# A change to a kernel

A Trainium2 kernel in Tile for eight cores. Each change is traced through the code before it is run; then its result is given, and at the end why.

## The reference

~~~python
import numpy as np
import jax
import jax.numpy as jnp
def _softmax(x, axis=-1):
    return jax.nn.softmax(x, axis=axis)
def _gelu(x):
    return jax.nn.gelu(x, approximate=True)
def _silu(x):
    return jax.nn.silu(x)
def _sigmoid(x):
    return jax.nn.sigmoid(x)
def _layernorm(x, axis=-1, eps=1e-05):
    m = jnp.mean(x, axis=axis, keepdims=True)
    v = jnp.var(x, axis=axis, keepdims=True)
    return (x - m) / jnp.sqrt(v + eps)
def _scatter_add(tgt, idx, src, axis=0):
    return tgt.at[idx].add(src)
def _segment_sum(src, seg, n):
    return jax.ops.segment_sum(src, seg, n)
kernel_name = 'mk_xattn_ffn_d1_seqx_r4_336b1c'
def setup_float32(seed: int=0):
    np.random.seed(seed)
    _w = jnp.asarray
    def _rec_inputs():
        import jax
        import jax.numpy as jnp
        _rk = jax.random.key(0)
        x = -0.0002928 + 1 * jax.random.normal(jax.random.fold_in(_rk, 1), (8, 256, 256), jnp.float32)
        _lenS = 256 - jax.random.randint(jax.random.fold_in(_rk, 7), (8,), 0, max(1, 256 // 4) + 1, jnp.int32)
        _lenS2 = 256 - jax.random.randint(jax.random.fold_in(_rk, 8), (8,), 0, max(1, 256 // 4) + 1, jnp.int32)
        _ctx_1024P = jax.random.normal(jax.random.fold_in(_rk, 11), (8, 16, 256), jnp.float32)
        _ctx_1024c = jax.random.dirichlet(jax.random.fold_in(_rk, 511), 0.3 * jnp.ones((16,), jnp.float32), (8, 256))
        _ctx_1024t = jnp.einsum('bsk,bkd->bsd', _ctx_1024c, _ctx_1024P)
        _ctx_1024t = _ctx_1024t * jax.lax.rsqrt(jnp.mean(jnp.square(_ctx_1024t)) + 1e-12) * 0.953939
        ctx_1024 = -1.39393e-06 + 0.999914 * (_ctx_1024t + 0.3 * jax.random.normal(jax.random.fold_in(_rk, 611), (8, 256, 256), jnp.float32))
        return (x, ctx_1024)
    x, ctx_1024 = _rec_inputs()
    def _L0_xattn_setup():
        import jax, jax.numpy as jnp
        import numpy as np
        E_PHI = 256
        E_F = 256
        HID = 256
        N_HEADS = 16
        HEAD_DIM = HID // N_HEADS
        key = jax.random.key(0)
        ks = jax.random.split(key, 9)
        B, S = (2, 512)
        s = 0.02
        return {'q': jax.random.normal(ks[0], (B, S, E_PHI), jnp.float32), 'k': jax.random.normal(ks[1], (B, S, E_PHI), jnp.float32), 'v': jax.random.normal(ks[2], (B, S, E_F), jnp.float32), 'W_q': jax.random.normal(ks[3], (E_PHI, HID), jnp.float32) * s, 'W_k': jax.random.normal(ks[4], (E_PHI, HID), jnp.float32) * s, 'W_v': jax.random.normal(ks[5], (E_F, HID), jnp.float32) * s, 'b_v': jax.random.normal(ks[6], (HID,), jnp.float32) * s, 'W_o': jax.random.normal(ks[7], (HID, E_F), jnp.float32) * s, 'b_o': jax.random.normal(ks[8], (E_F,), jnp.float32) * s}
    _L0_xattn_all = _L0_xattn_setup()
    _L0_xattn_in = {k: v for k, v in _L0_xattn_all.items() if k in ('W_q', 'W_k', 'W_v', 'b_v', 'W_o', 'b_o')}
    del _L0_xattn_all
    def _L0_ffn_setup():
        import jax, jax.numpy as jnp
        import numpy as np
        E = 8
        K = 2
        CAP_FACTOR = 1.0
        key = jax.random.key(0)
        k0, k1, k2, k3 = jax.random.split(key, 4)
        B, S, M, H = (4, 512, 256, 1024)
        x = jax.random.normal(k0, (B, S, M), jnp.float32)
        wg = jax.random.normal(k1, (M, E), jnp.float32) * 0.02
        w1 = jax.random.normal(k2, (E, M, H), jnp.float32) * 0.02
        b1 = jnp.zeros((E, H), jnp.float32)
        w2 = jax.random.normal(k3, (E, H, M), jnp.float32) * 0.02
        b2 = jnp.zeros((E, M), jnp.float32)
        return {'x': x, 'wg': wg, 'w1': w1, 'b1': b1, 'w2': w2, 'b2': b2}
    _L0_ffn_all = _L0_ffn_setup()
    _L0_ffn_in = {k: v for k, v in _L0_ffn_all.items() if k in ('wg', 'w1', 'b1', 'w2', 'b2')}
    del _L0_ffn_all
    return {'x': x, 'ctx_1024': ctx_1024, 'L0_xattn_W_q': _L0_xattn_in['W_q'], 'L0_xattn_W_k': _L0_xattn_in['W_k'], 'L0_xattn_W_v': _L0_xattn_in['W_v'], 'L0_xattn_b_v': _L0_xattn_in['b_v'], 'L0_xattn_W_o': _L0_xattn_in['W_o'], 'L0_xattn_b_o': _L0_xattn_in['b_o'], 'L0_ffn_wg': _L0_ffn_in['wg'], 'L0_ffn_w1': _L0_ffn_in['w1'], 'L0_ffn_b1': _L0_ffn_in['b1'], 'L0_ffn_w2': _L0_ffn_in['w2'], 'L0_ffn_b2': _L0_ffn_in['b2']}
def reference_float32(x, ctx_1024, L0_xattn_W_q, L0_xattn_W_k, L0_xattn_W_v, L0_xattn_b_v, L0_xattn_W_o, L0_xattn_b_o, L0_ffn_wg, L0_ffn_w1, L0_ffn_b1, L0_ffn_w2, L0_ffn_b2):
    import jax
    import jax.numpy as jnp
    def _L0_xattn_ref(q, k, v, W_q, W_k, W_v, b_v, W_o, b_o):
        import jax, jax.numpy as jnp
        import numpy as np
        E_PHI = 256
        E_F = 256
        HID = 256
        N_HEADS = 16
        HEAD_DIM = HID // N_HEADS
        B, S, _ = q.shape
        qh = (q @ W_q).reshape(B, S, N_HEADS, HEAD_DIM)
        kh = (k @ W_k).reshape(B, S, N_HEADS, HEAD_DIM)
        vh = (v @ W_v + b_v).reshape(B, S, N_HEADS, HEAD_DIM)
        scale = 1.0 / jnp.sqrt(jnp.float32(HEAD_DIM))
        scores = jnp.einsum('bihd,bjhd->bhij', qh, kh) * scale
        i = jnp.arange(S)[:, None]
        j = jnp.arange(S)[None, :]
        keep = (j < i) | (i == 0) & (j == 0)
        scores = jnp.where(keep, scores, jnp.float32(-jnp.inf))
        probs = jax.nn.softmax(scores, axis=-1)
        attn = jnp.einsum('bhij,bjhd->bihd', probs, vh).reshape(B, S, HID)
        return attn @ W_o + b_o
    def _L0_ffn_ref(x, wg, w1, b1, w2, b2):
        import jax, jax.numpy as jnp
        import numpy as np
        E = 8
        K = 2
        CAP_FACTOR = 1.0
        B, S, M = x.shape
        N = B * S
        capacity = int(CAP_FACTOR * K * N // E)
        xt = x.reshape(N, M)
        logits = xt @ wg
        scores = jax.nn.softmax(logits, axis=-1)
        topv, topi = jax.lax.top_k(scores, K)
        topv = topv / jnp.sum(topv, axis=-1, keepdims=True)
        masks = jax.nn.one_hot(topi.T, E, dtype=jnp.int32)
        flat = masks.reshape(K * N, E)
        locs = jnp.cumsum(flat, axis=0) - 1
        pos = jnp.sum(locs * flat, axis=-1).reshape(K, N).T
        valid = pos < capacity
        gate = topv * valid.astype(topv.dtype)
        pos_c = jnp.where(valid, pos, 0)
        xk = xt[:, None, :] * valid[..., None].astype(xt.dtype)
        disp = jnp.zeros((E, capacity, M), xt.dtype)
        disp = disp.at[topi, pos_c].add(xk)
        h = jax.nn.relu(jnp.einsum('ecm,emh->ech', disp, w1) + b1[:, None, :])
        y = jnp.einsum('ech,ehm->ecm', h, w2) + b2[:, None, :]
        out = jnp.sum(gate[..., None] * y[topi, pos_c], axis=1)
        return out.reshape(B, S, M)
    x = x + _L0_xattn_ref(_layernorm(x, axis=-1), ctx_1024, ctx_1024, L0_xattn_W_q, L0_xattn_W_k, L0_xattn_W_v, L0_xattn_b_v, L0_xattn_W_o, L0_xattn_b_o)
    x = x + _L0_ffn_ref(_layernorm(x, axis=-1), L0_ffn_wg, L0_ffn_w1, L0_ffn_b1, L0_ffn_w2, L0_ffn_b2)
    return x
_drawn_inputs = setup_float32
def setup_float32(seed=0):
    import zlib
    import numpy as np
    out = dict(_drawn_inputs(seed))
    spreads = {'L0_ffn_b1': (0.0, 0.1), 'L0_ffn_b2': (0.0, 0.1)}
    factors = {'L0_xattn_W_q': 7.937, 'L0_xattn_W_k': 7.055, 'L0_xattn_b_v': 4.772}
    for name, (base, spread) in spreads.items():
        noise = np.random.default_rng([zlib.crc32(name.encode()), seed]).standard_normal(out[name].shape)
        drawn = base * np.exp(spread * noise) if base else spread * noise
        out[name] = jnp.asarray(drawn.astype(out[name].dtype))
    for name, factor in factors.items():
        out[name] = (out[name] * factor).astype(out[name].dtype)
    return out
def setup_inputs():
    return {k: jnp.asarray(v).astype(jnp.bfloat16) for k, v in setup_float32(0).items()}
def reference(**inputs):
    out = reference_float32(**{k: v.astype(jnp.float32) for k, v in inputs.items()})
    return jax.tree.map(lambda v: v.astype(jnp.bfloat16), out)
~~~

## The kernel

This version passes the check below. Lines that stand in the diff are not repeated here, as marked.

~~~python
import contextlib
import numpy as np
import ml_dtypes
import concourse.bass as bass
from concourse import mybir
BF = mybir.dt.bfloat16
F32 = mybir.dt.float32
I32 = mybir.dt.int32
U32 = mybir.dt.uint32
ET = mybir.EngineType
ALU = mybir.AluOpType
ACT = mybir.ActivationFunctionType
AX = mybir.AxisListType
R8 = ("core_a", "core_b", "hbm")
NEG = -1.0e30
C_ID, C_ON, C_KR, A_END = 0, 128, 256, 258
C_N0, C_N1, C_T0, C_T1, M_END = 0, 128, 256, 384, 512
C_US, C_IO, C_E8, C_END = 0, 128, 640, 648
def input_shard_spec():
    return {"x": (R8, None, None), "ctx_1024": (R8, None, None)}
def _tables():
    p = np.arange(128)[:, None]
    f = np.arange(128)[None, :]
    a = np.zeros((128, A_END), np.float32)
    a[:, C_ID:C_ID + 128] = p == f
    a[:, C_KR] = -(p[:, 0] % 32 == 16).astype(np.float32)
    a[:, C_ON:C_ON + 128] = 1.0
    m = np.zeros((128, M_END), np.float32)
    c = np.zeros((128, C_END), np.float32)
    strict = np.where(f < p, 0.0, NEG)
    first = strict.copy()
    first[0, 0] = 0.0
    m[:, C_N0:C_N0 + 128] = first
    m[:, C_N1:C_N1 + 128] = strict
    m[:, C_T0:C_T0 + 128] = first.T
    m[:, C_T1:C_T1 + 128] = strict.T
    c[:, C_US:C_US + 128] = p < f
    c[:, C_IO:C_IO + 512] = np.arange(512)[None, :] - 256.0
    c[:, C_E8:C_E8 + 8] = np.arange(8)[None, :]
    rank = np.zeros((8, 128, 8), np.float32)
    for r in range(8):
        rank[r, :, :r] = 1.0
    bf = ml_dtypes.bfloat16
    return a.astype(bf), m.astype(bf), c.astype(bf), rank
def kernel(tc, ins, outs):
    nc = tc.nc
    out = outs[0]
    V, S, G, T = nc.vector, nc.scalar, nc.gpsimd, nc.tensor
    atab, mtab, ctab, rtab = _tables()
    atab = nc.inline_tensor(atab, "atab")
    mtab = nc.inline_tensor(mtab, "mtab")
    ctab = nc.inline_tensor(ctab, "ctab")
    rtab = nc.inline_tensor(rtab, "rtab")
    with contextlib.ExitStack() as es:
        cp = es.enter_context(tc.tile_pool(name="consts", bufs=1))
# ... lines 56 to 63 stand in the diff
            return ps.tile(list(shape), dt, tag="e", bufs=2, name=name)
        def one(name, shape=(128, 512), dt=F32):
            return ps.tile(list(shape), dt, tag="q", bufs=2, name=name)
        S.preload_act_table_set("natural_log_exp_and_others")
        x_sb = ap.tile([128, 2, 256], BF, name="x_sb")
        c_sb = ap.tile([128, 2, 256], BF, name="c_sb")
        cta = cp.tile([128, A_END], BF, name="cta")
        mt = cp.tile([128, M_END], BF, name="mt")
        ct = cp.tile([128, C_END], BF, name="ct")
        wraw = {n: wp.tile([128, 2, 256], BF, name="w" + n) for n in "qkvo"}
        ld = lambda n: ins["L0_xattn_W_" + n][:, :].rearrange("(k p) f -> p k f", p=128)
# ... lines 75 to 81 stand in the diff
        nc.sync.dma_start(out=cta[:], in_=atab[:, :])
        nc.sync.dma_start(out=wraw["q"][:], in_=ld("q"))
        nc.sync.dma_start(out=wraw["k"][:], in_=ld("k"))
        nc.sync.dma_start(out=mt[:], in_=mtab[:, :])
        nc.sync.dma_start(out=wraw["v"][:], in_=ld("v"))
# ... lines 87 to 96 stand in the diff
            b = wp.tile([128, 8, 256], BF, name=f"w2_{e}")
            nc.sync.dma_start(out=a[:], in_=ins["L0_ffn_w1"][e].rearrange("(k p) h -> p k h", p=128))
            nc.sync.dma_start(out=b[:], in_=ins["L0_ffn_w2"][e].rearrange("(k p) h -> p k h", p=128))
            w1.append(a)
            w2.append(b)
        pid = nc.sync.partition_id()
        nc.sync.dma_start(out=rt[:], in_=rtab[bass.ds(pid, 1), :, :].rearrange("o p r -> (o p) r"))
        ident = cta[:, C_ID:C_ID + 128]
        ones = cta[:, C_ON:C_ON + 128]
        ustrict = ct[:, C_US:C_US + 128]
        zz = cp.tile([128, 512], BF, name="zz")
        wqp = wp.tile([128, 2, 16, 32], BF, name="wqp")
        wkp = wp.tile([128, 2, 16, 32], BF, name="wkp")
        krow = cp.tile([128, 1], F32, name="krow")
        eps = cp.tile([128, 1], F32, name="eps")
        mpad = ap.tile([128, 2, 16, 32], BF, name="mpad")
        va = ap.tile([128, 2, 16, 17], BF, name="va")
        xn = ap.tile([128, 2, 256], BF, name="xn")
        cT = ap.tile([128, 2, 256], BF, name="cT")
        xT = ap.tile([128, 2, 256], BF, name="xT")
        kb = ap.tile([128, 4, 256], BF, name="kb")
        qb = ap.tile([128, 4, 256], BF, name="qb")
# ... lines 119 to 129 stand in the diff
        rden = ap.tile([128, 2, 16], F32, name="rden")
# ... lines 131 to 142 stand in the diff
            return mt[:, c:c + 128].unsqueeze(1).to_broadcast([128, 4, 128])
        def transp_t(w, src, t):
            for k in range(2):
                T.transpose(w[:, k, :], src[:, t, k * 128:(k + 1) * 128], ident)
# ... lines 147 to 152 stand in the diff
        dummy(5)
        mv1 = tp.tile([128, 2, 2], F32, name="mv1")
        for t in range(2):
            st = tp.tile([128, 6], F32, name=f"st1{t}", tag="st")
            V.bn_stats(out=st[:], in_=x_sb[:, t, :])
            V.bn_aggr(out=mv1[:, t, :], in_=st[:])
        rs1 = tp.tile([128, 2], F32, name="rs1")
        S.activation(out=rs1[:], in_=mv1[:, :, 1], func=ACT.Ln, bias=eps[:])
        S.activation(out=rs1[:], in_=rs1[:], func=ACT.Exp, scale=-0.5)
        cps_ = [ex(f"tpc{t}", (128, 2, 128), BF) for t in range(2)]
        for t in range(2):
            transp_t(cps_[t], c_sb, t)
        dummy(2)
        vcopy(cT[:, :, 0:128], cps_[0][:])
        scopy(cT[:, :, 128:256], cps_[1][:])
        V.tensor_copy(out=krow[:], in_=cta[:, C_KR:C_KR + 1])
        for t in range(2):
            V.tensor_scalar(out=xn[:, t, :], in0=x_sb[:, t, :], scalar1=mv1[:, t, 0:1], scalar2=rs1[:, t:t + 1], op0=ALU.subtract, op1=ALU.mult)
        V.tensor_scalar(out=wqp[:, :, :, 0:16], in0=wraw["q"][:].rearrange("p k (h c) -> p k h c", c=16), scalar1=0.25, scalar2=None, op0=ALU.mult)
        V.tensor_copy(out=wkp[:, :, :, 0:16], in_=wraw["k"][:].rearrange("p k (h c) -> p k h c", c=16))
        xps_ = [ex(f"tpx{t}", (128, 2, 128), BF) for t in range(2)]
        for t in range(2):
            transp_t(xps_[t], xn, t)
            (scopy if t else vcopy)(xT[:, :, t * 128:(t + 1) * 128], xps_[t][:])
        qps = [one(f"qps{i}", (128, 2, 256)) for i in range(2)]
        kps = [big(f"kps{i}") for i in range(2)]
        for q in range(4):
            for k in range(2):
                T.matmul(kps[q // 2][:, (q % 2) * 256:(q % 2 + 1) * 256], lhsT=wkp[:, k, 4 * q:4 * q + 4, :].rearrange("p h c -> p (h c)"), rhs=cT[:, k, :], start=(k == 0), stop=(k == 1))
        for q in range(4):
            for k in range(2):
                T.matmul(qps[q // 2][:, q % 2, :], lhsT=wqp[:, k, 4 * q:4 * q + 4, :].rearrange("p h c -> p (h c)"), rhs=xT[:, k, :], start=(k == 0 and q % 2 == 0), stop=(k == 1), skip_group_check=True)
        for hf in range(2):
            S.activation(out=kb[:, 2 * hf:2 * hf + 2, :].rearrange("p q t -> p (q t)"), in_=kps[hf][:], func=ACT.Identity, bias=krow[:])
        V.tensor_copy(out=qb[:, 0:2, :], in_=qps[0][:])
        S.copy(out=qb[:, 2:4, :], in_=qps[1][:])
        def vproj():
            vps = ex("vps", (128, 2, 256))
            for t in range(2):
                T.matmul(vps[:, t], lhsT=ones[0:1, :], rhs=brow[:, 0, :], start=True, stop=False)
                for k in range(2):
                    T.matmul(vps[:, t], lhsT=cT[:, k, t * 128:(t + 1) * 128], rhs=wraw["v"][:, k, :], start=False, stop=(k == 1))
            S.copy(out=va[:, :, :, 0:16], in_=vps[:].rearrange("p t (h c) -> p t h c", c=16))
        def pair(tiles, lhs, rhs, jp, mask):
            for q in range(4):
                for j2 in range(2):
                    P = slice(64 * jp + 32 * j2, 64 * jp + 32 * j2 + 32)
                    T.matmul(tiles[j2][:, q * 128:(q + 1) * 128], lhsT=lhs(P, q), rhs=rhs(P, q), start=(q == 0 or mask is None), stop=(mask is None), skip_group_check=True)
            if mask is not None:
                for j2 in range(2):
                    T.matmul(tiles[j2][:], lhsT=ident, rhs=mask4(mask), start=False, stop=True, skip_group_check=True)
            return [w[:].rearrange("p (q i) -> p q i", q=4) for w in tiles]
        def sunit(nm, t, jt, jp, mask):
            return pair([big(f"{nm}{jp}{j2}") for j2 in range(2)], lambda P, q: qb[P, q, t * 128:(t + 1) * 128], lambda P, q: kb[P, q, jt * 128:(jt + 1) * 128], jp, mask)
        def tunit(blk, kt, t, jp, mask, al):
            us = pair([al(f"t{blk}{jp}{j2}") for j2 in range(2)], lambda P, q: kb[P, q, kt * 128:(kt + 1) * 128], lambda P, q: qb2[P, q, t * 128:(t + 1) * 128], jp, mask)
            for j2 in range(2):
                S.activation(out=pT[:, blk].rearrange("p (q j) i -> p j q i", j=4)[:, 2 * jp + j2], in_=us[j2], func=ACT.Exp)
        mx4 = mpad[:].rearrange("p t (q j) c -> p t j q c", j=4)
        def addmax(t, jp, eng):
            P = slice(64 * jp, 64 * jp + 64)
            for q in range(4):
                T.matmul(qps[q // 2][P, q % 2, t * 128:(t + 1) * 128], lhsT=mpad[:, t, 4 * q + 2 * jp:4 * q + 2 * jp + 2, :].rearrange("p h c -> p (h c)"), rhs=ident, start=False, stop=True, skip_group_check=True)
            for i in range(2):
                eng(qb2[P, 2 * i:2 * i + 2, t * 128:(t + 1) * 128], qps[i][P, :, t * 128:(t + 1) * 128])
        def rmax(dst, u):
            V.tensor_reduce(out=dst, in_=u, axis=AX.X, op=ALU.max)
        def s0(jp):
            return sunit("s0_", 0, 0, jp, C_N0)
        def s1(jt, jp):
            return sunit(f"s1{jt}_", 1, jt, jp, C_N1 if jt else None)
        def max0(jp, us):
            for j2 in range(2):
                rmax(mx4[:, 0, 2 * jp + j2, :, 16], us[j2])
        def max1(jt, jp, us):
            for j2 in range(2):
                rmax(mtmp[:, jp, jt, j2], us[j2])
        def both1(jp):
            V.tensor_tensor(out=mx4[:, 1, 2 * jp:2 * jp + 2, :, 16], in0=mtmp[:, jp, 0], in1=mtmp[:, jp, 1], op=ALU.max)
        def t0(jp, al):
            tunit(0, 0, 0, jp, C_T0, al)
        def t1(jp, al):
            tunit(1, 0, 1, jp, None, al)
        def t2(jp, al):
            tunit(2, 1, 1, jp, C_T1, al)
        def small_setup():
            wsum = big("wsum", (128, 8))
            for k in range(2):
                T.matmul(wsum[:], lhsT=ones, rhs=wg[:, k, :], start=(k == 0), stop=(k == 1))
# ... lines 242 to 250 stand in the diff
        u = s0(0)
        max0(0, u)
        vproj()
        u = s1(1, 0)
        max1(1, 0, u)
        both1(0)
        addmax(0, 0, scopy)
        u = s0(1)
        max0(1, u)
        t0(0, ex)
        addmax(1, 0, scopy)
        u = s1(0, 1)
        max1(0, 1, u)
        t1(0, ex)
        u = s1(1, 1)
        max1(1, 1, u)
        both1(1)
        addmax(0, 1, scopy)
        t2(0, ex)
        t0(1, big)
        addmax(1, 1, vcopy)
# ... lines 272 to 288 stand in the diff
            V.tensor_tensor(out=at[:, t].rearrange("p (h c) -> p h c", c=16), in0=av4[:, :, 0:16], in1=rden[:, t, :].unsqueeze(2).to_broadcast([128, 16, 16]), op=ALU.mult)
        def attT(t):
            w = ex(f"tpa{t}", (128, 2, 128), BF)
# ... lines 292 to 318 stand in the diff
            V.bn_stats(out=st[:], in_=ow[t][:, 0])
# ... lines 320 to 343 stand in the diff
        cum = ap.tile([128, 2, 2, 8], BF, name="cum")
        idf = ap.tile([128, 2, 2], F32, name="idf")
# ... lines 346 to 400 stand in the diff
        with tc.collective(replica_groups=[list(range(8))], shared_outs=[call[:]], sems=1) as cc:
            (recv,) = cc.sems
            inc = cc.remote_dma_broadcast_einops(call[:], cnt[:], remote_sem=recv, repeat="R p f -> S p R f")
            cc.wait_inc(recv, inc, acquire=[call[:]])
        df = ap.tile([128, 2], F32, name="df")
        rr = ap.tile([128, 2, 2], F32, name="rr")
        g1 = ap.tile([128, 2, 2], F32, name="g1")
        prod = ap.tile([128, 2, 2, 2, 8], F32, name="prod")
        ro = ap.tile([128, 2, 8], F32, name="ro")
        slot = ap.tile([128, 2, 2, 2], F32, name="slot")
        cw = ap.tile([128, 8, 16], F32, name="cw")
        gk = ap.tile([128, 2, 2], F32, name="gk")
        gm = ap.tile([128, 2, 2, 512], BF, name="gm")
        gte = ap.tile([128, 2, 8], BF, name="gte")
        gTe = ap.tile([8, 2, 128], BF, name="gTe")
        G.tensor_tensor(out=df[:], in0=mx[:, :, 1], in1=mx[:, :, 0], op=ALU.subtract)
        G.tensor_tensor(out=df[:], in0=df[:], in1=rs2[:], op=ALU.mult)
        G.tensor_tensor(out=ro[:], in0=lsel[:], in1=offc[:, 0:8].unsqueeze(1).to_broadcast([128, 2, 8]), op=ALU.add)
        G.tensor_tensor(out=prod[:, 0], in0=msk[:], in1=ro[:].unsqueeze(1).to_broadcast([128, 2, 2, 8]), op=ALU.mult)
        def addtree(z, n):
            while n > 1:
                n //= 2
                G.tensor_tensor(out=z(0, n), in0=z(0, n), in1=z(n, 2 * n), op=ALU.add)
        addtree(lambda a, b: prod[:, 0, :, :, a:b], 8)
        G.tensor_tensor(out=cw[:], in0=call[:], in1=rt[:].unsqueeze(2).to_broadcast([128, 8, 16]), op=ALU.mult)
        G.tensor_tensor(out=cw[:, :, 8:16], in0=cw[:, :, 8:16], in1=call[:, :, 0:8], op=ALU.add)
        addtree(lambda a, b: cw[:, a:b], 8)
        G.tensor_tensor(out=prod[:, 1], in0=lp[:], in1=cw[:, 0].rearrange("p (k e) -> p k e", k=2).unsqueeze(2).to_broadcast([128, 2, 2, 8]), op=ALU.add)
        G.tensor_tensor(out=prod[:, 1], in0=prod[:, 1], in1=msk[:], op=ALU.mult)
        addtree(lambda a, b: prod[:, 1, :, :, a:b], 8)
        G.tensor_scalar(out=gk[:], in0=prod[:, 1, :, :, 0], scalar1=512.0, scalar2=None, op0=ALU.is_lt)
        def gates():
            S.activation(out=rr[:, 1, :], in_=df[:], func=ACT.Exp)
            V.tensor_scalar(out=rr[:, 0, :], in0=rr[:, 1, :], scalar1=1.0, scalar2=None, op0=ALU.add)
            V.reciprocal(out=g1[:, 0, :], in_=rr[:, 0, :])
            V.tensor_tensor(out=g1[:, 1, :], in0=g1[:, 0, :], in1=rr[:, 1, :], op=ALU.mult)
            G.tensor_tensor(out=gk[:], in0=gk[:], in1=g1[:], op=ALU.mult)
            G.tensor_tensor(out=prod[:, 1], in0=msk[:], in1=gk[:].unsqueeze(3).to_broadcast([128, 2, 2, 8]), op=ALU.mult)
            G.tensor_tensor(out=gte[:], in0=prod[:, 1, 0], in1=prod[:, 1, 1], op=ALU.add)
        def gmat(t, k):
            V.tensor_scalar(out=gm[:, t, k, :], in0=ct[:, C_IO:C_IO + 512], scalar1=prod[:, 0, k, t, 0:1], scalar2=gk[:, k, t:t + 1], op0=ALU.is_equal, op1=ALU.mult)
            if k:
# ... lines 443 to 449 stand in the diff
            d = bank(f"d{e}", "d", 2)
# ... lines 451 to 479 stand in the diff
            for st in range(4):
                T.transpose(gp[:, st, t * 128:(t + 1) * 128], gm[:, t, 0, st * 128:(st + 1) * 128], ident)
        dispatch(0)
# ... lines 483 to 490 stand in the diff
            if e + 3 < 8:
                dispatch(e + 3)
            if e + 5 < 8:
                onehot(e + 5)
            if e == 1:
                gates()
            if 3 <= e < 7:
                gmat((e - 3) // 2, (e - 3) % 2)
            if e + 1 < 8:
                layer1(e + 1)
            layer2(e)
        gp = bank("gp", "d", 2, (128, 4, 256), BF)
        gtrans(0)
        gtrans(1)
        vcopy(gT[:], gp[:])
        gtp = bank("gtp", "h", 4, (8, 2, 128), BF)
        for t in range(2):
            T.transpose(gtp[:, t, :], gte[:, t, :], ident)
        scopy(gTe[:], gtp[:])
        ysl = ap.tile([128, 4, 256], BF, name="ysl")
        for st in range(4):
            yp = bank(f"yp{st}", "h", 4, (128, 256), BF)
            for m in range(2):
                T.transpose(yp[:, m * 128:(m + 1) * 128], yT[:, m, st * 128:(st + 1) * 128], ident)
            (scopy if st % 2 else vcopy)(ysl[:, st], yp[:])
        fin = [ap.tile([128, 256], BF, name=f"fin{t}") for t in range(2)]
        every = [ap.tile([128, 8, 256], BF, name=f"every{t}") for t in range(2)]
        for t in range(2):
            comb = bank(f"comb{t}", "d", 2, (128, 256))
            T.matmul(comb[:], lhsT=gTe[:, t, :], rhs=b2sb[:], start=True, stop=False)
            for st in range(4):
                T.matmul(comb[:], lhsT=gT[:, st, t * 128:(t + 1) * 128], rhs=ysl[:, st], start=False, stop=(st == 3))
            V.tensor_tensor(out=fin[t][:], in0=comb[:], in1=acc[:, t], op=ALU.add)
        sched.__exit__(None, None, None)
        with tc.collective(replica_groups=[list(range(8))], shared_outs=[every[0][:], every[1][:]], sems=2) as cc:
            incs = [cc.remote_dma_broadcast_einops(every[t][:], fin[t][:], remote_sem=cc.sems[t], repeat="R p f -> S p R f") for t in range(2)]
            for t in range(2):
                cc.wait_inc(cc.sems[t], incs[t], acquire=[every[t][:]])
        for t in range(2):
            for h in range(2):
                (nc.sync if h else nc.scalar).dma_start(out=out[4 * h:4 * h + 4, t * 128:(t + 1) * 128, :].rearrange("r p d -> p r d"), in_=every[t][:, 4 * h:4 * h + 4])
~~~

## The check

Each version is built for the chip and then run in the instruction-level simulator with its race detector on. The run must end, and the outputs must be finite and agree with the reference within bounds. A version can fail by a data race, a semaphore race, a deadlock, NaN or inf, wrong values, a read of memory that it has not written, or a refusal by the build. The simulator fills memory that was never written with NaN and refuses most reads of bytes that still belong to an earlier tile. Tile gives a tile its slot at its first write; tiles of one tag take their slots in the order in which the code first writes them, while other ready work may be reordered; a deadlock over slots is found when the kernel is built.

## Change 1, to the kernel above

~~~diff
--- before.py
+++ after.py
@@ -56,8 +56,7 @@
         wp = es.enter_context(tc.tile_pool(name="weights", bufs=1))
         ap = es.enter_context(tc.tile_pool(name="acts", bufs=1))
         tp = es.enter_context(tc.tile_pool(name="tmp", bufs=2))
-        ps1 = contextlib.ExitStack()
-        ps = ps1.enter_context(tc.tile_pool(name="ps", bufs=1, space=bass.MemoryType.PSUM))
+        ps = es.enter_context(tc.tile_pool(name="ps", bufs=1, space=bass.MemoryType.PSUM))
         def big(name, shape=(128, 512), dt=F32):
             return ps.tile(list(shape), dt, tag="w", bufs=4, name=name)
         def ex(name, shape=(128, 512), dt=F32):
@@ -75,7 +74,8 @@
         rt = cp.tile([128, 8], F32, name="rt")
         brow = cp.tile([1, 2, 256], BF, name="brow")
         wg = wp.tile([128, 2, 8], BF, name="wg")
-        b1raw = cp.tile([64, 128], BF, name="b1raw")
+        b1p = cp.tile([128, 128], BF, name="b1p")
+        boT = cp.tile([128, 2], BF, name="boT")
         b2sb = cp.tile([8, 256], BF, name="b2sb")
         nc.sync.dma_start(out=x_sb[:], in_=ins["x"][0].rearrange("(a p) d -> p a d", p=128))
         nc.scalar.dma_start(out=c_sb[:], in_=ins["ctx_1024"][0].rearrange("(a p) d -> p a d", p=128))
@@ -87,10 +87,11 @@
         nc.sync.dma_start(out=brow[:, 0, :], in_=ins["L0_xattn_b_v"][:].unsqueeze(0))
         nc.sync.dma_start(out=brow[:, 1, :], in_=ins["L0_xattn_b_o"][:].unsqueeze(0))
         nc.sync.dma_start(out=wg[:], in_=ins["L0_ffn_wg"][:, :].rearrange("(k p) e -> p k e", p=128))
-        nc.sync.dma_start(out=b1raw[:], in_=ins["L0_ffn_b1"][:, :].rearrange("e (t p) -> (e t) p", p=128))
         nc.sync.dma_start(out=wraw["o"][:], in_=ld("o"))
+        nc.sync.dma_start(out=boT[:], in_=ins["L0_xattn_b_o"][:].rearrange("(k p) -> p k", p=128))
         nc.sync.dma_start(out=ct[:], in_=ctab[:, :])
         nc.sync.dma_start(out=b2sb[:], in_=ins["L0_ffn_b2"][:, :])
+        nc.sync.dma_start(out=b1p[0:64, :], in_=ins["L0_ffn_b1"][:, :].rearrange("e (t p) -> (e t) p", p=128))
         w1, w2 = [], []
         for e in range(8):
             a = wp.tile([128, 2, 1024], BF, name=f"w1_{e}")
@@ -119,11 +120,13 @@
         qb2 = ap.tile([128, 4, 256], BF, name="qb2")
         pT = ap.tile([128, 3, 16, 128], BF, name="pT")
         mtmp = ap.tile([128, 2, 2, 2, 4], F32, name="mtmp")
-        b1T = cp.tile([128, 64], F32, name="b1T")
+        crow = cp.tile([1, 16], F32, name="crow")
+        xrT = ap.tile([128, 2, 256], BF, name="xrT")
+        woT = wp.tile([128, 2, 256], BF, name="woT")
+        wgo = wp.tile([128, 2, 2, 8], BF, name="wgo")
         wgc = wp.tile([128, 2, 8], F32, name="wgc")
         wgh = wp.tile([128, 2, 2, 8], BF, name="wgh")
         acc = ap.tile([128, 2, 256], F32, name="acc")
-        accT = ap.tile([128, 2, 256], BF, name="accT")
         x2 = ap.tile([128, 2, 256], BF, name="x2")
         at = ap.tile([128, 2, 256], BF, name="at")
         aT = ap.tile([128, 2, 256], BF, name="aT")
@@ -131,12 +134,16 @@
         mx = ap.tile([128, 2, 8], F32, name="mx")
         idx = ap.tile([128, 2, 8], U32, name="idx")
         rs2 = ap.tile([128, 2], F32, name="rs2")
+        nmr = ap.tile([128, 2], F32, name="nmr")
         V.memset(zz[:], 0.0)
         V.memset(wqp[:], 0.0)
         V.memset(eps[:], 1e-5)
         G.memset(wkp[:], 0.0)
         G.memset(mpad[:], 0.0)
         G.memset(va[:, :, :, 16:17], 1.0)
+        G.memset(b1p[64:128, :], 0.0)
+        G.memset(crow[:, 0:8], 1.0)
+        G.memset(crow[:, 8:16], 0.0)
         vcopy = lambda o, i: V.tensor_copy(out=o, in_=i)
         scopy = lambda o, i: S.copy(out=o, in_=i)
         def mask4(c):
@@ -147,6 +154,12 @@
         sched = tc.manual_schedule(engines={ET.PE, ET.DVE, ET.Activation})
         sched.__enter__()
         warm = big("warm")
+        creg = {}
+        for eng, et in ((T, ET.PE), (S, ET.Activation), (V, ET.DVE)):
+            for v in (1, 2, 256):
+                r = nc.alloc_register(et, f"c{v}_{et.name}")
+                eng.reg_mov(r, v)
+                creg[et, v] = r
         def dummy(n, cols=512):
             for i in range(n):
                 T.matmul(warm[:, 0:cols], lhsT=zz[:, 0:128], rhs=zz[:, 0:cols], start=True, stop=True)
@@ -242,9 +255,6 @@
             V.scalar_tensor_tensor(out=wgc[:], in0=wsum[:].unsqueeze(1).to_broadcast([128, 2, 8]), scalar=-1.0 / 256, in1=wg[:], op0=ALU.mult, op1=ALU.add)
             V.tensor_copy(out=wgh[:, 0], in_=wgc[:])
             V.tensor_tensor(out=wgh[:, 1], in0=wgc[:], in1=wgh[:, 0], op=ALU.subtract)
-            bp = big("bp", (128, 64), BF)
-            T.transpose(bp[:], b1raw[:], ident[0:64, 0:64])
-            V.tensor_copy(out=b1T[:], in_=bp[:])
         small_setup()
         u = s1(0, 0)
         max1(0, 0, u)
@@ -272,17 +282,45 @@
         t1(1, big)
         t2(1, ex)
         avp = {}
+        xrp = one("xrp", (128, 2, 256), BF)
+        wop = one("wop", (128, 2, 256), BF)
+        for t in range(2):
+            for k in range(2):
+                T.transpose(xrp[:, k, t * 128:(t + 1) * 128], x_sb[:, t, k * 128:(k + 1) * 128], ident)
+        vcopy(xrT[:], xrp[:])
+        for t in range(2):
+            for k in range(2):
+                T.transpose(wop[:, k, t * 128:(t + 1) * 128], wraw["o"][:, t, k * 128:(k + 1) * 128], ident)
+        vcopy(woT[:], wop[:])
+        for t in range(2):
+            avp[t] = one(f"avp{t}")
+        lps = [avp[t][:, 304:312] for t in range(2)]
+        wgp = avp[0][:, 288:304].rearrange("p (k e) -> p k e", k=2)
+        def dummy2(n):
+            for i in range(n):
+                T.matmul(avp[1][:, 320:512], lhsT=zz[:, 0:128], rhs=zz[:, 0:192], start=False, stop=True, skip_group_check=True)
+        for k in range(2):
+            for i in range(4):
+                kd, hl = i % 2, i // 2
+                T.matmul(wgp[:, k], lhsT=woT[:, kd, k * 128:(k + 1) * 128], rhs=wgh[:, hl, kd, :], start=(i == 0 and k == 0), stop=(i == 3), skip_group_check=True)
+        V.tensor_copy(out=wgo[:, 0], in_=wgp)
+        V.tensor_tensor(out=wgo[:, 1], in0=wgp, in1=wgo[:, 0], op=ALU.subtract)
+        for t in range(2):
+            for i in range(4):
+                kd, hl = i % 2, i // 2
+                T.matmul(lps[t], lhsT=xrT[:, kd, t * 128:(t + 1) * 128], rhs=wgh[:, hl, kd, :], start=(i == 0 and t == 1), stop=False, skip_group_check=True)
+                T.matmul(lps[t], lhsT=boT[:, kd:kd + 1].to_broadcast([128, 128]), rhs=wgh[:, hl, kd, :], start=False, stop=False, skip_group_check=True)
         def av(t):
-            a = avp[t] = one(f"avp{t}")
+            a = avp[t]
             for j in range(4):
                 for q in range(4):
                     h = 4 * q + j
                     o = a[:, h * 17:h * 17 + 17]
                     if t == 0:
-                        T.matmul(o, lhsT=pT[:, 0, h, :], rhs=va[:, 0, h, :], start=True, stop=True)
+                        T.matmul(o, lhsT=pT[:, 0, h, :], rhs=va[:, 0, h, :], start=False, stop=True, skip_group_check=True)
                     else:
-                        T.matmul(o, lhsT=pT[:, 1, h, :], rhs=va[:, 0, h, :], start=True, stop=False)
-                        T.matmul(o, lhsT=pT[:, 2, h, :], rhs=va[:, 1, h, :], start=False, stop=True)
+                        T.matmul(o, lhsT=pT[:, 1, h, :], rhs=va[:, 0, h, :], start=False, stop=False, skip_group_check=True)
+                        T.matmul(o, lhsT=pT[:, 2, h, :], rhs=va[:, 1, h, :], start=False, stop=True, skip_group_check=True)
         def norm(t):
             av4 = avp[t][:, 0:272].rearrange("p (h c) -> p h c", c=17)
             V.reciprocal(out=rden[:, t, :], in_=av4[:, :, 16])
@@ -292,27 +330,19 @@
             transp_t(w, at, t)
             scopy(aT[:, :, t * 128:(t + 1) * 128], w[:])
         ow = {}
-        def oproj(t):
-            ts_ = slice(t * 128, (t + 1) * 128)
+        def oproj0(t):
             w = ow[t] = big(f"ow{t}", (128, 2, 256))
-            ot = ex(f"ot{t}", (128, 2, 128))
-            for m in range(2):
-                T.matmul(ot[:, m], lhsT=x_sb[:, t, m * 128:(m + 1) * 128], rhs=ident, start=True, stop=False)
-                T.matmul(ot[:, m], lhsT=brow[:, 1, m * 128:(m + 1) * 128], rhs=ones[0:1, :], start=False, stop=False)
-                for k in range(2):
-                    T.matmul(ot[:, m], lhsT=wraw["o"][:, k, m * 128:(m + 1) * 128], rhs=aT[:, k, ts_], start=False, stop=(k == 1))
-            scopy(accT[:, :, ts_], ot[:])
             T.matmul(w[:, 0], lhsT=ident, rhs=x_sb[:, t], start=True, stop=False)
             T.matmul(w[:, 0], lhsT=ones[0:1, :], rhs=brow[:, 1, :], start=False, stop=False)
-            for k in range(2):
-                T.matmul(w[:, 0], lhsT=aT[:, k, ts_], rhs=wraw["o"][:, k, :], start=False, stop=(k == 1))
+        def oproj(t):
+            for k in range(2):
+                T.matmul(ow[t][:, 0], lhsT=aT[:, k, t * 128:(t + 1) * 128], rhs=wraw["o"][:, k, :], start=False, stop=(k == 1))
         def logits(t):
-            lps = one(f"lps{t}", (128, 8))
             for i in range(4):
                 k, hl = i % 2, i // 2
-                T.matmul(lps[:], lhsT=accT[:, k, t * 128:(t + 1) * 128], rhs=wgh[:, hl, k, :], start=(i == 0), stop=(i == 3))
-            V.max(out=mx[:, t, :], in_=lps[:])
-            V.max_index(out=idx[:, t, :], in_max=mx[:, t, :], in_values=lps[:])
+                T.matmul(lps[t], lhsT=aT[:, k, t * 128:(t + 1) * 128], rhs=wgo[:, hl, k, :], start=False, stop=(i == 3), skip_group_check=True)
+            V.max(out=mx[:, t, :], in_=lps[t])
+            V.max_index(out=idx[:, t, :], in_max=mx[:, t, :], in_values=lps[t])
         mv2 = tp.tile([128, 2, 2], F32, name="mv2")
         def stats(t):
             st = tp.tile([128, 6], F32, name=f"st2{t}", tag="st")
@@ -320,24 +350,23 @@
             V.bn_aggr(out=mv2[:, t, :], in_=st[:])
             S.activation(out=rs2[:, t:t + 1], in_=mv2[:, t, 1:2], func=ACT.Ln, bias=eps[:])
             S.activation(out=rs2[:, t:t + 1], in_=rs2[:, t:t + 1], func=ACT.Exp, scale=-0.5)
-            scopy(acc[:, t], ow[t][:, 0])
         def norm2(t):
-            V.tensor_scalar(out=x2[:, t], in0=ow[t][:, 0], scalar1=mv2[:, t, 0:1], scalar2=rs2[:, t:t + 1], op0=ALU.subtract, op1=ALU.mult)
+            V.scalar_tensor_tensor(out=nmr[:, t:t + 1], in0=mv2[:, t, 0:1], scalar=-1.0, in1=rs2[:, t:t + 1], op0=ALU.mult, op1=ALU.mult)
+            S.activation(out=x2[:, t], in_=ow[t][:, 0], func=ACT.Identity, scale=rs2[:, t:t + 1], bias=nmr[:, t:t + 1])
         av(0)
         norm(0)
         av(1)
         attT(0)
         norm(1)
+        oproj0(0)
+        logits(0)
+        attT(1)
         oproj(0)
-        attT(1)
-        stats(0)
+        oproj0(1)
+        logits(1)
         oproj(1)
-        logits(0)
-        stats(1)
-        logits(1)
-        norm2(0)
         def bank(name, tag, bufs, shape=(128, 2, 256), dt=F32):
-            return ps.tile(list(shape), dt, tag=tag, bufs=bufs, name=name)
+            return ps.tile(list(shape), dt, tag={"h": "w", "d": "e", "y": "q"}[tag], bufs=bufs, name=name)
         e8 = ct[:, C_E8:C_E8 + 8].unsqueeze(1).unsqueeze(1).to_broadcast([128, 2, 2, 8])
         msk = ap.tile([128, 2, 2, 8], BF, name="msk")
         m12 = ap.tile([128, 2, 8], BF, name="m12")
@@ -346,55 +375,68 @@
         V.tensor_copy(out=idf[:], in_=idx[:, :, 0:2].rearrange("p t k -> p k t"))
         i4 = idf[:].unsqueeze(3).to_broadcast([128, 2, 2, 8])
         V.tensor_tensor(out=msk[:], in0=e8, in1=i4, op=ALU.is_equal)
+        V.tensor_tensor(out=cum[:], in0=e8, in1=i4, op=ALU.is_gt)
         V.tensor_tensor(out=m12[:], in0=msk[:, 0], in1=msk[:, 1], op=ALU.add)
-        V.tensor_tensor(out=cum[:], in0=e8, in1=i4, op=ALU.is_gt)
-        ra = one("ra")
-        cb = one("cb")
-        for k in range(2):
-            T.matmul(ra[:, 0:16], lhsT=ustrict, rhs=msk[:, k].rearrange("p t e -> p (t e)"), start=(k == 0), stop=False, skip_group_check=True)
-        for k in range(2):
-            T.matmul(ra[:, 8:16], lhsT=ones, rhs=msk[:, k, 0, :], start=False, stop=(k == 1), skip_group_check=True)
-        for t in range(2):
-            T.matmul(cb[:, 0:8], lhsT=ones, rhs=m12[:, t, :], start=(t == 0), stop=(t == 1))
+        yy = [bank(f"y{i}", "y", 2) for i in range(2)]
+        for y in yy:
+            T.matmul(y[:].rearrange("p a b -> p (a b)"), lhsT=zz[:, 0:128], rhs=zz[:], start=True, stop=True)
+        ra = ex("ra")
+        cb = ex("cb")
+        lq = ra[:, 16:48].rearrange("p (k t e) -> p k t e", k=2, t=2)
         for k in range(2):
             for t in range(2):
-                T.matmul(cb[:, 8:16], lhsT=ones, rhs=cum[:, k, t, :], start=(k == 0 and t == 0), stop=(k == 1 and t == 1))
-        for t in range(2):
-            T.matmul(cb[:, 16:32], lhsT=ones, rhs=msk[:, :, t, :], start=(t == 0), stop=(t == 1))
-        lq = ra[:, 16:48].rearrange("p (k t e) -> p k t e", k=2, t=2)
+                T.matmul(cb[:, 0:8], lhsT=ones, rhs=msk[:, k, t, :], start=(k == 0 and t == 0), stop=(k == 1 and t == 1), skip_group_check=True)
+        for t in range(2):
+            T.matmul(cb[:, 16:32], lhsT=ones, rhs=msk[:, :, t, :], start=(t == 0), stop=(t == 1), skip_group_check=True)
+        for k in range(2):
+            for t in range(2):
+                T.matmul(cb[:, 8:16], lhsT=ones, rhs=cum[:, k, t, :], start=(k == 0 and t == 0), stop=(k == 1 and t == 1), skip_group_check=True)
+        for k in range(2):
+            T.matmul(ra[:, 8:16], lhsT=ones, rhs=msk[:, k, 0, :], start=(k == 0), stop=False, skip_group_check=True)
+        for t in range(2):
+            for k in range(2):
+                T.matmul(ra[:, t * 8:t * 8 + 8], lhsT=ustrict, rhs=msk[:, k, t, :], start=False, stop=(k == 1), skip_group_check=True)
         T.matmul(ra[:, 16:48], lhsT=ustrict, rhs=msk[:].rearrange("p k t e -> p (k t e)"), start=True, stop=False, skip_group_check=True)
         T.matmul(lq[:, :, 1, :], lhsT=ones, rhs=msk[:, :, 0, :], start=False, stop=True, skip_group_check=True)
+        stats(0)
+        stats(1)
         lsel = ap.tile([128, 2, 8], F32, name="lsel")
-        V.scalar_tensor_tensor(out=lsel[:], in0=m12[:], scalar=-256.0, in1=ra[:, 0:16].rearrange("p (t e) -> p t e", t=2), op0=ALU.mult, op1=ALU.add)
         pe_ = [[ap.tile([128, 256], BF, name=f"pe{t}_{e}") for e in range(8)] for t in range(2)]
         def onehot(e):
             for t in range(2):
-                V.tensor_scalar(out=pe_[t][e][:], in0=ct[:, C_IO:C_IO + 256], scalar1=lsel[:, t, e:e + 1], scalar2=None, op0=ALU.is_equal)
+                o, i = pe_[t][e][:], ct[:, C_IO:C_IO + 256]
+                if e >= 2:
+                    o, i = (z.shape_from_register(V.shape_register(e)) for z in (o, i))
+                V.tensor_scalar(out=o, in0=i, scalar1=lsel[:, t, e:e + 1], scalar2=None, op0=ALU.is_equal)
+        ni = ap.tile([1, 16], I32, name="ni")
+        V.tensor_tensor(out=ni[:], in0=cb[0:1, 0:16], in1=crow[:], op=ALU.max)
+        V.scalar_tensor_tensor(out=lsel[:], in0=m12[:], scalar=-256.0, in1=ra[:, 0:16].rearrange("p (t e) -> p t e", t=2), op0=ALU.mult, op1=ALU.add)
+        norm2(0)
         norm2(1)
         onehot(0)
-        ni = ap.tile([1, 16], I32, name="ni")
-        V.tensor_scalar(out=ni[:, 0:8], in0=cb[0:1, 0:8], scalar1=1.0, scalar2=None, op0=ALU.max)
-        V.tensor_copy(out=ni[:, 8:16], in_=cb[0:1, 8:16])
         offc = ap.tile([128, 24], F32, name="offc")
         V.tensor_copy(out=offc[:], in_=cb[:, 8:32])
+        lp = ap.tile([128, 2, 2, 8], F32, name="lp")
+        V.tensor_copy(out=lp[:], in_=lq)
         onehot(1)
         why = "counts and prefix sums of the 512 local assignments"
         offv = None
         for eng, et in ((T, ET.PE), (S, ET.Activation), (V, ET.DVE)):
             _, nv = nc.values_load_multi_w_load_instructions(ni[0:1, 0:8], [et], min_val=1, max_val=256, skip_runtime_bounds_check_because=why)
-            if et == ET.Activation:
+            o1, o2, o256 = (creg[et, v] for v in (1, 2, 256))
+            if et == ET.PE:
+                for g in range(2):
+                    eng.move_shape([eng.shape_register(16 + 4 * g + i) for i in range(4)], [[(0, nv[4 * g + i]), (o1, o2), (o1, o1), (o1, o1)] for i in range(4)])
+            for g in range(2):
+                    eng.move_shape([eng.shape_register(8 + 4 * g + i) for i in range(4)], [[(o1, nv[4 * g + i]), (o256, o2), (o1, o1), (o1, o1)] for i in range(4)])
+            if et != ET.Activation:
+                for g in range(2):
+                    eng.move_shape([eng.shape_register(4 * g + i) for i in range(4)], [[(o1, nv[4 * g + i]), (o1, o1), (o1, o1), (o1, o1)] for i in range(4)])
+            else:
                 _, offv = nc.values_load_multi_w_load_instructions(ni[0:1, 8:16], [et], min_val=0, max_val=512, skip_runtime_bounds_check_because=why)
-            for g in range(2):
-                eng.move_shape([eng.shape_register(4 * g + i) for i in range(4)], [[(1, nv[4 * g + i])] for i in range(4)])
-            if et != ET.PE:
-                for g in range(2):
-                    eng.move_shape([eng.shape_register(8 + 4 * g + i) for i in range(4)], [[(1, nv[4 * g + i]), (256, 2)] for i in range(4)])
-        lp = ap.tile([128, 2, 2, 8], F32, name="lp")
-        V.tensor_copy(out=lp[:], in_=lq)
         onehot(2)
-        ps1.close()
-        ps = es.enter_context(tc.tile_pool(name="ps2", bufs=1, space=bass.MemoryType.PSUM))
-        yy = [bank(f"y{i}", f"y{i}", 1) for i in range(2)]
+        for t in range(2):
+            scopy(acc[:, t], ow[t][:, 0])
         cnt = ap.tile([128, 16], F32, name="cnt")
         G.tensor_copy(out=cnt[:], in_=offc[:, 8:24])
         call = ap.tile([128, 8, 16], F32, name="call")
@@ -443,7 +485,7 @@
                 V.tensor_tensor(out=gm[:, t, 0], in0=gm[:, t, 0], in1=gm[:, t, 1], op=ALU.add)
         xd = [ap.tile([128, 2, 256], BF, name=f"xd{e}") for e in range(8)]
         yT = ap.tile([128, 2, 768], BF, name="yT")
-        hT = [[ap.tile([128, 256], BF, name=f"hT{i}_{ht}") for ht in range(8)] for i in range(2)]
+        hT = [[ap.tile([128, 2, 256], BF, name=f"hT{i}_{hp}") for hp in range(4)] for i in range(2)]
         r1 = lambda eng, a, e: a.shape_from_register(eng.shape_register(e))
         r2 = lambda eng, a, e: a.shape_from_register(eng.shape_register(8 + e))
         def dispatch(e):
@@ -451,29 +493,29 @@
             for m in range(2):
                 for t in range(2):
                     T.matmul(r1(T, d[:, m], e), lhsT=x2[:, t, m * 128:(m + 1) * 128], rhs=r1(T, pe_[t][e][:], e), start=(t == 0), stop=(t == 1), skip_group_check=True)
-            if e % 2:
+            if e == 0:
                 S.activation(out=r2(S, xd[e][:], e), in_=r2(S, d[:], e), func=ACT.Copy)
             else:
                 V.tensor_copy(out=r2(V, xd[e][:], e), in_=r2(V, d[:], e))
         def layer1(e):
             for hp in range(4):
                 h = bank(f"h{e}_{hp}", "h", 4)
-                for j in range(2):
-                    ht = 2 * hp + j
-                    for k in range(2):
-                        T.matmul(r1(T, h[:, j], e), lhsT=w1[e][:, k, ht * 128:(ht + 1) * 128], rhs=r1(T, xd[e][:, k], e), start=(k == 0), stop=(k == 1), skip_group_check=True)
-                for j in range(2):
-                    ht = 2 * hp + j
-                    bias = b1T[:, e * 8 + ht:e * 8 + ht + 1]
-                    if j:
-                        S.activation(out=r1(S, hT[e % 2][ht][:], e), in_=r1(S, h[:, j], e), func=ACT.Relu, bias=bias)
-                    else:
-                        V.tensor_scalar(out=r1(V, hT[e % 2][ht][:], e), in0=r1(V, h[:, j], e), scalar1=bias, scalar2=0.0, op0=ALU.add, op1=ALU.max)
+                c = e * 8 + 2 * hp
+                sel = ident[:, c:c + 2].unsqueeze(2).to_broadcast([128, 2, 256])
+                T.matmul(r2(T, h[:], e), lhsT=b1p[:], rhs=sel.shape_from_register(T.shape_register(16 + e)), start=True, stop=False, skip_group_check=True)
+                for k in range(2):
+                    for j in range(2):
+                        ht = 2 * hp + j
+                        T.matmul(r1(T, h[:, j], e), lhsT=w1[e][:, k, ht * 128:(ht + 1) * 128], rhs=r1(T, xd[e][:, k], e), start=False, stop=(k == 1), skip_group_check=True)
+                if hp % 2:
+                    S.activation(out=r2(S, hT[e % 2][hp][:], e), in_=r2(S, h[:], e), func=ACT.Relu)
+                else:
+                    V.tensor_scalar(out=r2(V, hT[e % 2][hp][:], e), in0=r2(V, h[:], e), scalar1=0.0, scalar2=None, op0=ALU.max)
         def layer2(e):
             y = yy[e % 2]
             for m in range(2):
                 for ht in range(8):
-                    T.matmul(r1(T, y[:, m], e), lhsT=w2[e][:, ht, m * 128:(m + 1) * 128], rhs=r1(T, hT[e % 2][ht][:], e), start=(ht == 0), stop=(ht == 7), skip_group_check=True)
+                    T.matmul(r1(T, y[:, m], e), lhsT=w2[e][:, ht, m * 128:(m + 1) * 128], rhs=r1(T, hT[e % 2][ht // 2][:, ht % 2], e), start=(ht == 0), stop=(ht == 7), skip_group_check=True)
             S.activation(out=yT[:, :, bass.ds(offv[e], 256)], in_=y[:], func=ACT.Copy)
         gT = ap.tile([128, 4, 256], BF, name="gT")
         def gtrans(t):
@@ -483,8 +525,6 @@
         dispatch(1)
         onehot(3)
         dispatch(2)
-        for y in yy:
-            T.matmul(y[:].rearrange("p a b -> p (a b)"), lhsT=zz[:, 0:128], rhs=zz[:], start=True, stop=True)
         layer1(0)
         onehot(4)
         for e in range(8):
~~~

### Trace

1. Hunks in order.
 - The PSUM pool `ps` is no longer closed midway.
 - `b1raw` is replaced by `b1p` [128,128], and `boT` is added with one DMA.
 - `b1T` and `accT` go; `crow`, `xrT`, `woT`, `wgo`, `nmr` come, with three GpSimd memsets.
 - `creg` holds constants 1, 2, 256 per engine.
 - The `bp` transpose goes.
 - `xrp`, `wop` and an early `avp` take tag "q"; logits accumulate in `avp[t]` columns 304:312.
 - `oproj` is split, and norm2 moves to ScalarE.
 - `bank` maps h, d, y onto tags w, e, q; `ra`, `cb` move to tag e; `yy` is written earlier.
 - Shape registers gain indices 16..23 on PE.
 - `hT` is paired, and b1 is added by a matmul.

2. Bank count. Tags w, e, q hold 4+2+2 = 8 banks of 2 KiB, the whole of PSUM. `bank` is called with h/4, d/2, y/2, equal to the tags' bufs. The largest shapes, (128,2,256) F32 and (128,4,256) BF, are 2048 bytes. `ps2` is gone, so nothing else asks for a bank.

3. Does tag q deadlock? The first writes run qps0, qps1, xrp, wop, avp0, avp1, y0, y1. `xrp` needs qps0, last read by `addmax(1,1,vcopy)`, which precedes it. `avp[0]` needs xrp released by `vcopy(xrT[:], xrp[:])`, before it in code. The y0 and y1 matmuls need both avp tiles; their last readers are `norm` and `V.max_index`, all placed earlier, and none waits for later PE work. No cycle.

4. Tags e and w. `ra` and `cb` follow the tpa tiles, which `scopy(aT...)` frees. They hold both e slots until `lsel`, `lp`, `ni`, `offc` are read, all before `dispatch(0)`. d2 then waits for d0 or d1; d0 is freed by the ScalarE copy, and d1 is freed on VectorE; neither stands behind a later PE product. In tag w, ow0 and ow1 are last read by `scopy(acc[:, t], ow[t][:, 0])`, before layer1(0). Each h tile is consumed by an evacuation that needs only matmuls already issued. Closed.

5. Written bits in `avp[0]`. The Trainium skill's PSUM page says a start matmul clears the bits over the whole bank, and later unflagged writes overwrite where clear. For k=0, i=0, `start=(i == 0 and k == 0)` clears the bank and writes 288:296. At k=1, i=0 there is no start: columns 296:304 are clear, so they are overwritten; i=1..3 add. `lps[0]` has `start=(i == 0 and t == 1)`, false for t=0; columns 304:312 are clear, so the first write overwrites and 7 more add. In av(0), h=0 writes 0:17 and h=15 writes 255:272, each once, onto clear bits.
 In `avp[1]`, t=1, i=0 starts and clears; the av(1) pairs overwrite and then add. No later start hits either bank before `logits` adds its four products. `manual_schedule` fixes PE order. `dummy2` has no printed call.

6. Does the logit algebra hold? wop block [k,t] is the transpose of W_o rows t, columns k, so `woT[d, kd, f]` = W_o[f,d]. The product with `wgh[:, hl, kd]` gives (W_o wgc)[f-block k]. wgo[:,0] is its bf16 high part and wgo[:,1] the residue. `lps` then sums x·wgc (xrT), b_o·wgc (`boT[:, kd:kd+1].to_broadcast`, the same value for all 128 tokens) and a·wgo. This equals the old accT·wgc without rounding accT. The x tensor is bf16, so xrT is exact. `wgo`'s tensor_tensor has one PSUM input only; its output goes to SBUF.

7. `boT` DMA: source "(k p) -> p k" makes 2-byte runs, 256 elements. The skill's DMA page says such a last dim lowers to one descriptor per element, which is slow and far below 65,535. Whether the builder demands a flag for it, the skill does not say; the destination is step 1 over 2.

8. `ow[t]`: oproj0 starts the group with x and b_o, and oproj adds two products with stop at k=1. Between them, logits and attT(1) write other banks. `stats` reads after stop. The scale and bias of norm2 give rs·x + (−mean·rs), with nmr = (mean·−1)·rs2 written by VectorE first. ScalarE takes [128,1] operands for both. acc has its copy before the final add.

9. `ra`: 8:16 starts (k=0), then adds k=1; 0:8 k=0 finds clear bits, overwrites, k=1 adds; t=1 adds ustrict to 8:16. Then 16:48 starts: bits of 0:16 clear, their data kept. `lq[:, :, 1, :]` adds onto bits just set. `cb`: 0:8 ends before the start at 16:32, which ends before the start at 8:16. Each group completes before the next clear; values equal the old ones. `ni` is max(counts,1) and max(offsets,0): crow 0:8 is 1 and 8:16 is 0, both memset by GpSimd. One PSUM input, int32 in SBUF.

10. Registers. PE sets 16..23, 8..15, and, under `et != ET.Activation`, 0..7. VectorE sets 8..15 and 0..7. ScalarE sets only 8..15, plus offv. Uses: r1(T), r2(T), 16+e on PE; r1(V) in onehot and r2(V); on ScalarE only r2(S), in dispatch(0) and odd hp. Every use has a write. The first register onehot, e=2, follows the loop; onehot(0) and (1) use plain shapes. The creg registers are written once, so the bare register is never stale. Whether 24 shape registers exist on PE is not shown by the printed lines.

11. Partial writes. onehot(e>=2) fills nv[e] columns of pe_, and dispatch reads r1, the same nv. xd is written by r2 and read by r1 per k. `hT[e%2][hp]` is written through (1,nv),(256,2) and read at [:, ht%2] over nv. With a count of 0, nv is 1 and column 0 is written. No unwritten column is read.

12. Bias matmul. For e=0, hp=0, c=0; e=3, hp=2, c=28; e=7, hp=3, c=62, columns 62:64. `sel`[k,j,i] = ident[k,c+j]. Register 16+e is (0,nv),(1,2), innermost first as in (1,nv),(256,2), so out[p,j,i] = b1p[c+j,p], which is b1[e,(2hp+j)*128+p]. Rows 64:128 of b1p are zeroed by `G.memset(b1p[64:128, :], 0.0)`, so no NaN times zero. The start clears the bank; the k, j matmuls add on set bits; Relu follows. Old bias and relu are reproduced.

13. `yy` full reads. `S.activation(... in_=y[:])` reads 512 columns though layer2 writes nv per half; the zz matmul, now before `cb`, still wrote all 512. Later columns hold finite data of expert e−2, overwritten in yT by the next expert, as offsets rise and ScalarE is in order. Space: xrT and woT add 2 KiB per partition, accT gives back 1 KiB, and hT is 8×1024 against 16×512 bytes. Growth is small.

14. Weighing. No data fault follows from the printed lines. The riskiest new access is `lps[0]` and av(0) accumulating without their own start; it is closed by `start=(i == 0 and k == 0)` on wgp, first in that bank. The remaining doubt is builder acceptance of PE shape registers 16..23 and the 2-byte `boT` DMA. The forecast is a pass.

Verdict before the run: it passes the check (chance of passing: 77 in 100).

### Result

The version passed the check.

## Why change 1 passed

A near version gave wrong values:

~~~text
AssertionError: relative error 1.717660e-01 > 2e-2
assert 0.1717659824808242 < 0.02
~~~

From that version to this one:

~~~diff
--- before.py
+++ after.py
@@ -299,9 +299,9 @@
         def dummy2(n):
             for i in range(n):
-                T.matmul(avp[1][:, 320:512], lhsT=zz[:, 0:128], rhs=zz[:, 0:192], start=True, stop=True, skip_group_check=True)
+                T.matmul(avp[1][:, 320:512], lhsT=zz[:, 0:128], rhs=zz[:, 0:192], start=False, stop=True, skip_group_check=True)
         for k in range(2):
             for i in range(4):
                 kd, hl = i % 2, i // 2
-                T.matmul(wgp[:, k], lhsT=woT[:, kd, k * 128:(k + 1) * 128], rhs=wgh[:, hl, kd, :], start=(i == 0), stop=(i == 3), skip_group_check=True)
+                T.matmul(wgp[:, k], lhsT=woT[:, kd, k * 128:(k + 1) * 128], rhs=wgh[:, hl, kd, :], start=(i == 0 and k == 0), stop=(i == 3), skip_group_check=True)
         V.tensor_copy(out=wgo[:, 0], in_=wgp)
         V.tensor_tensor(out=wgo[:, 1], in0=wgp, in1=wgo[:, 0], op=ALU.subtract)
@@ -309,5 +309,5 @@
             for i in range(4):
                 kd, hl = i % 2, i // 2
-                T.matmul(lps[t], lhsT=xrT[:, kd, t * 128:(t + 1) * 128], rhs=wgh[:, hl, kd, :], start=(i == 0), stop=False, skip_group_check=True)
+                T.matmul(lps[t], lhsT=xrT[:, kd, t * 128:(t + 1) * 128], rhs=wgh[:, hl, kd, :], start=(i == 0 and t == 1), stop=False, skip_group_check=True)
                 T.matmul(lps[t], lhsT=boT[:, kd:kd + 1].to_broadcast([128, 128]), rhs=wgh[:, hl, kd, :], start=False, stop=False, skip_group_check=True)
         def av(t):
@@ -318,7 +318,7 @@
                     o = a[:, h * 17:h * 17 + 17]
                     if t == 0:
-                        T.matmul(o, lhsT=pT[:, 0, h, :], rhs=va[:, 0, h, :], start=True, stop=True, skip_group_check=True)
+                        T.matmul(o, lhsT=pT[:, 0, h, :], rhs=va[:, 0, h, :], start=False, stop=True, skip_group_check=True)
                     else:
-                        T.matmul(o, lhsT=pT[:, 1, h, :], rhs=va[:, 0, h, :], start=True, stop=False, skip_group_check=True)
+                        T.matmul(o, lhsT=pT[:, 1, h, :], rhs=va[:, 0, h, :], start=False, stop=False, skip_group_check=True)
                         T.matmul(o, lhsT=pT[:, 2, h, :], rhs=va[:, 1, h, :], start=False, stop=True, skip_group_check=True)
         def norm(t):
@@ -394,7 +394,7 @@
         for k in range(2):
             T.matmul(ra[:, 8:16], lhsT=ones, rhs=msk[:, k, 0, :], start=(k == 0), stop=False, skip_group_check=True)
-        for k in range(2):
-            T.matmul(ra[:, 0:8], lhsT=ustrict, rhs=msk[:, k, 0, :], start=(k == 0), stop=(k == 1), skip_group_check=True)
-            T.matmul(ra[:, 8:16], lhsT=ustrict, rhs=msk[:, k, 1, :], start=False, stop=(k == 1), skip_group_check=True)
+        for t in range(2):
+            for k in range(2):
+                T.matmul(ra[:, t * 8:t * 8 + 8], lhsT=ustrict, rhs=msk[:, k, t, :], start=False, stop=(k == 1), skip_group_check=True)
         T.matmul(ra[:, 16:48], lhsT=ustrict, rhs=msk[:].rearrange("p k t e -> p (k t e)"), start=True, stop=False, skip_group_check=True)
         T.matmul(lq[:, :, 1, :], lhsT=ones, rhs=msk[:, :, 0, :], start=False, stop=True, skip_group_check=True)
~~~

The easiest place to break is `avp[t]`, where the logit sum `avp[t][:, 304:312]` stays open while `av(t)` fills the heads beside it. The rule is the PSUM skill page's: a start clears the written bits of the whole 2 KiB bank, in the quadrants written, keeps the data, and the next write without start overwrites where the bit is clear.

Here `av` uses `start=False`. In `avp[0]` the only start is `start=(i == 0 and k == 0)`; in `avp[1]` it is `start=(i == 0 and t == 1)`. The head columns are then still clear, so each first write overwrites, and the open logits keep their bits until `logits(t)` adds.

The near version had `start=True` in `av`. The first product in `logits(t)` then overwrote the x and b_o terms, so experts were chosen from the attention term alone.

It had a second clear in `ra`: the start on `ra[:, 0:8]` came after the `ones` product in `ra[:, 8:16]`, so `ustrict` overwrote that count and the second tile's positions lost the first tile's count. For `ra[:, 0:16]` the passing order starts once, at 8:16, and then uses `start=False`; the start at 16:48 comes after both halves are summed.

The other changed flags alter no value: the extra starts on `wgp` and `lps[0]` came when the earlier groups in that bank were complete, and `dummy2` has no printed call. The 0.1717 error, which the value comparison reports, therefore comes from one of these two clears or from both. The message does not say how much each gave, and neither was run alone.

On a chip. No chip run of this version is shown, and a pass in the simulator leaves that open.

The trace in hindsight. Steps 5 and 9 decided it: "No later start hits either bank before `logits` adds its four products", and the single start before both halves of `ra[:, 0:16]` are summed. These are the two places where the near version differs in effect.

One step is inexact. Step 13 says "Later columns hold finite data of expert e−2". For experts 0 and 1 they hold the zeros from `zz`, and past the count of e−2 they hold an older expert's data or zeros. The values are finite either way, so the conclusion stands.

The result settles the two open doubts of step 14 for the builder and simulator: the shape registers 16 to 23 on PE and the `boT` DMA with 2-byte runs.

To carry over. When a change lets several accumulation groups share one PSUM bank, list every start in issue order and check that none falls between the first and last product of another group in that bank.
